# Stage-one tile pipeline: x loads, tile stores, the sort's partition exchanges, and the q/k normalisation on GpSimd

A Trainium2 kernel in raw Bass, reviewed for correctness before it was run.

## The reference

~~~python
import numpy as np
import jax
import jax.numpy as jnp
def _softmax(x, axis=-1):
    return jax.nn.softmax(x, axis=axis)
def _gelu(x):
    return jax.nn.gelu(x, approximate=True)
def _silu(x):
    return jax.nn.silu(x)
def _sigmoid(x):
    return jax.nn.sigmoid(x)
def _layernorm(x, axis=-1, eps=1e-05):
    m = jnp.mean(x, axis=axis, keepdims=True)
    v = jnp.var(x, axis=axis, keepdims=True)
    return (x - m) / jnp.sqrt(v + eps)
def _scatter_add(tgt, idx, src, axis=0):
    return tgt.at[idx].add(src)
def _segment_sum(src, seg, n):
    return jax.ops.segment_sum(src, seg, n)
kernel_name = 'mk_gps_d1_gnn_r8_0aa927'
def setup_inputs(seed: int=0):
    np.random.seed(seed)
    _w = jnp.asarray
    def _rec_inputs():
        import jax
        import jax.numpy as jnp
        _gk = jax.random.key(seed)
        x = -0.0003713 + 1 * jax.random.normal(jax.random.fold_in(_gk, 1), (6250, 256), jnp.float32)
        src = jax.random.randint(jax.random.fold_in(_gk, 2), (200000,), 0, 6250, jnp.int32)
        dst = jnp.minimum((6250 * jax.random.uniform(jax.random.fold_in(_gk, 3), (200000,)) ** 2.0).astype(jnp.int32), 49999)
        _o = jnp.argsort(dst, stable=True)
        src = src[_o]
        dst = dst[_o]
        return (x, src, dst)
    x, src, dst = _rec_inputs()
    def _L0_gnn_setup():
        import jax, jax.numpy as jnp
        import numpy as np
        N = 6250
        E = 50000
        IN_CH = 256
        HEADS = 4
        OUT_CH = 64
        HID = HEADS * OUT_CH
        ALPHA = 0.2
        LN_EPS = 1e-05
        key = jax.random.key(seed)
        ks = jax.random.split(key, 8)
        h = jax.random.normal(ks[0], (N, IN_CH), dtype=jnp.float32)
        edge_row = jax.random.randint(ks[1], (E,), 0, N, dtype=jnp.int32)
        edge_col = jax.random.randint(ks[2], (E,), 0, N, dtype=jnp.int32)
        def xavier(k, shape, fan_in, fan_out):
            lim = np.sqrt(6.0 / (fan_in + fan_out)).astype(np.float32)
            return jax.random.uniform(k, shape, jnp.float32, -lim, lim)
        W = xavier(ks[3], (IN_CH, HID), IN_CH, HID)
        attn_fc = xavier(ks[4], (HEADS, 2 * OUT_CH), 2 * OUT_CH, 1)
        ln_gamma = jnp.ones((HID,), jnp.float32)
        ln_beta = jnp.zeros((HID,), jnp.float32)
        ffn_w = xavier(ks[5], (HID, HID), HID, HID)
        ffn_b = jnp.zeros((HID,), jnp.float32)
        return {'h': h, 'edge_row': edge_row, 'edge_col': edge_col, 'W': W, 'attn_fc': attn_fc, 'ln_gamma': ln_gamma, 'ln_beta': ln_beta, 'ffn_w': ffn_w, 'ffn_b': ffn_b}
    _L0_gnn_all = _L0_gnn_setup()
    _L0_gnn_in = {k: v for k, v in _L0_gnn_all.items() if k in ('W', 'attn_fc', 'ln_gamma', 'ln_beta', 'ffn_w', 'ffn_b')}
    del _L0_gnn_all
    def _L0_mix_setup():
        import jax, jax.numpy as jnp
        import numpy as np
        A, Bc, Cc = (0.5, 1.0, 1.0)
        H = 8
        EPS = 1e-12
        def _normalize(t):
            n = jnp.linalg.norm(t, axis=-1, keepdims=True)
            return t / jnp.maximum(n, EPS)
        key = jax.random.key(seed)
        ks = jax.random.split(key, 5)
        B, N, C = (8, 256, 256)
        D = C // H
        x = jax.random.normal(ks[0], (B, N, C), dtype=jnp.float32)
        Wqkv = jax.random.normal(ks[1], (3 * H * D, C), dtype=jnp.float32) * 0.02
        bqkv = jnp.zeros((3 * H * D,), dtype=jnp.float32)
        Wproj = jax.random.normal(ks[2], (C, H * D), dtype=jnp.float32) * 0.02
        bproj = jnp.zeros((C,), dtype=jnp.float32)
        temperature = jnp.ones((1, H, 1, 1), dtype=jnp.float32)
        return {'x': x, 'Wqkv': Wqkv, 'bqkv': bqkv, 'Wproj': Wproj, 'bproj': bproj, 'temperature': temperature}
    _L0_mix_all = _L0_mix_setup()
    _L0_mix_in = {k: v for k, v in _L0_mix_all.items() if k in ('Wqkv', 'bqkv', 'Wproj', 'bproj', 'temperature')}
    del _L0_mix_all
    def _L0_ffn_setup():
        import jax, jax.numpy as jnp
        import numpy as np
        E = 8
        K = 2
        D = 256
        H = 512
        DOUT = 256
        EPS = 1e-05
        key = jax.random.key(seed)
        ks = jax.random.split(key, 9)
        s = 0.02
        return {'x': jax.random.normal(ks[0], (4, 1024, D), jnp.float32), 'gamma': 1.0 + 0.05 * jax.random.normal(ks[1], (D,), jnp.float32), 'beta': 0.05 * jax.random.normal(ks[2], (D,), jnp.float32), 'Wr': 0.01 * jax.random.normal(ks[3], (D, E), jnp.float32), 'br': jnp.zeros((E,), jnp.float32), 'W1': s * jax.random.normal(ks[4], (E, D, H), jnp.float32), 'b1': s * jax.random.normal(ks[5], (E, H), jnp.float32), 'W2': s * jax.random.normal(ks[6], (E, H, DOUT), jnp.float32), 'b2': s * jax.random.normal(ks[7], (E, DOUT), jnp.float32)}
    _L0_ffn_all = _L0_ffn_setup()
    _L0_ffn_in = {k: v for k, v in _L0_ffn_all.items() if k in ('gamma', 'beta', 'Wr', 'br', 'W1', 'b1', 'W2', 'b2')}
    del _L0_ffn_all
    return {'x': x, 'src': src, 'dst': dst, 'L0_gnn_W': _L0_gnn_in['W'], 'L0_gnn_attn_fc': _L0_gnn_in['attn_fc'], 'L0_gnn_ln_gamma': _L0_gnn_in['ln_gamma'], 'L0_gnn_ln_beta': _L0_gnn_in['ln_beta'], 'L0_gnn_ffn_w': _L0_gnn_in['ffn_w'], 'L0_gnn_ffn_b': _L0_gnn_in['ffn_b'], 'L0_mix_Wqkv': _L0_mix_in['Wqkv'], 'L0_mix_bqkv': _L0_mix_in['bqkv'], 'L0_mix_Wproj': _L0_mix_in['Wproj'], 'L0_mix_bproj': _L0_mix_in['bproj'], 'L0_mix_temperature': _L0_mix_in['temperature'], 'L0_ffn_gamma': _L0_ffn_in['gamma'], 'L0_ffn_beta': _L0_ffn_in['beta'], 'L0_ffn_Wr': _L0_ffn_in['Wr'], 'L0_ffn_br': _L0_ffn_in['br'], 'L0_ffn_W1': _L0_ffn_in['W1'], 'L0_ffn_b1': _L0_ffn_in['b1'], 'L0_ffn_W2': _L0_ffn_in['W2'], 'L0_ffn_b2': _L0_ffn_in['b2']}
def reference(x, src, dst, L0_gnn_W, L0_gnn_attn_fc, L0_gnn_ln_gamma, L0_gnn_ln_beta, L0_gnn_ffn_w, L0_gnn_ffn_b, L0_mix_Wqkv, L0_mix_bqkv, L0_mix_Wproj, L0_mix_bproj, L0_mix_temperature, L0_ffn_gamma, L0_ffn_beta, L0_ffn_Wr, L0_ffn_br, L0_ffn_W1, L0_ffn_b1, L0_ffn_W2, L0_ffn_b2):
    import jax
    import jax.numpy as jnp
    def _L0_gnn_ref(h, edge_row, edge_col, W, attn_fc, ln_gamma, ln_beta, ffn_w, ffn_b):
        import jax, jax.numpy as jnp
        import numpy as np
        N = 6250
        E = 50000
        IN_CH = 256
        HEADS = 4
        OUT_CH = 64
        HID = HEADS * OUT_CH
        ALPHA = 0.2
        LN_EPS = 1e-05
        Wh = (h @ W).reshape(N, HEADS, OUT_CH)
        Wh_i = Wh[edge_row]
        Wh_j = Wh[edge_col]
        a_src = attn_fc[:, :OUT_CH]
        a_dst = attn_fc[:, OUT_CH:]
        e = jnp.einsum('ehd,hd->eh', Wh_i, a_src) + jnp.einsum('ehd,hd->eh', Wh_j, a_dst)
        e = jax.nn.leaky_relu(e, negative_slope=ALPHA)
        e = jnp.exp(e - jnp.max(e, axis=0, keepdims=True))
        e_sum = jax.ops.segment_sum(e, edge_row, num_segments=N)
        alpha = e / (e_sum[edge_row] + 1e-15)
        h_new = jax.ops.segment_sum(Wh_j * alpha[..., None], edge_row, num_segments=N)
        h_new = h_new.reshape(N, HID) + Wh.reshape(N, HID)
        mu = jnp.mean(h_new, axis=-1, keepdims=True)
        var = jnp.var(h_new, axis=-1, keepdims=True)
        h_new = (h_new - mu) * jax.lax.rsqrt(var + LN_EPS) * ln_gamma + ln_beta
        return jax.nn.relu(h_new @ ffn_w + ffn_b)
    def _L0_mix_ref(x, Wqkv, bqkv, Wproj, bproj, temperature):
        import jax, jax.numpy as jnp
        import numpy as np
        A, Bc, Cc = (0.5, 1.0, 1.0)
        H = 8
        EPS = 1e-12
        def _normalize(t):
            n = jnp.linalg.norm(t, axis=-1, keepdims=True)
            return t / jnp.maximum(n, EPS)
        B, N, C = x.shape
        D = C // H
        scale = float(D) ** 0.25
        qkv = (x @ Wqkv.T + bqkv).reshape(B, N, 3, H, D)
        qkv = jnp.transpose(qkv, (2, 0, 3, 1, 4))
        q, k, v = (qkv[0], qkv[1], qkv[2])
        q = q * scale
        v1 = jnp.concatenate([jnp.ones((B, H, N, 1), dtype=v.dtype), v], axis=-1)
        qn = _normalize(q) * (scale * temperature)
        kn = _normalize(k) * scale
        vN = v1 / N
        kv_mod = jnp.einsum('bhni,bhnj,bhne->bhije', kn, kn, vN)
        kv = jnp.einsum('bhnd,bhne->bhde', kn, vN)
        vsum = jnp.sum(vN, axis=-2)[:, :, None, :]
        y = A * jnp.einsum('bhni,bhnj,bhije->bhne', qn, qn, kv_mod) + scale ** 2 * Bc * jnp.einsum('bhnd,bhde->bhne', qn, kv) + scale ** 4 * Cc * vsum
        y_norm, y = (y[..., :1], y[..., 1:])
        y = y / y_norm
        out = jnp.transpose(y, (0, 2, 1, 3)).reshape(B, N, H * D)
        return out @ Wproj.T + bproj
    def _L0_ffn_ref(x, gamma, beta, Wr, br, W1, b1, W2, b2):
        import jax, jax.numpy as jnp
        import numpy as np
        E = 8
        K = 2
        D = 256
        H = 512
        DOUT = 256
        EPS = 1e-05
        mu = jnp.mean(x, axis=-1, keepdims=True)
        var = jnp.mean(jnp.square(x - mu), axis=-1, keepdims=True)
        xn = (x - mu) * jax.lax.rsqrt(var + EPS) * gamma + beta
        logits = jnp.einsum('bsd,de->bse', xn, Wr) + br
        top_vals, top_idx = jax.lax.top_k(logits, K)
        w = jax.nn.softmax(top_vals, axis=-1)
        w_full = jnp.einsum('bsk,bske->bse', w, jax.nn.one_hot(top_idx, E, dtype=w.dtype))
        y = jnp.zeros(x.shape[:-1] + (DOUT,), x.dtype)
        for e in range(E):
            h = jax.nn.gelu(jnp.einsum('bsd,dh->bsh', xn, W1[e]) + b1[e], approximate=False)
            y_e = jnp.einsum('bsh,hd->bsd', h, W2[e]) + b2[e]
            y = y + y_e * w_full[..., e, None]
        return y
    xn = _layernorm(x, axis=-1)
    x = x + _L0_gnn_ref(xn, src, dst, L0_gnn_W, L0_gnn_attn_fc, L0_gnn_ln_gamma, L0_gnn_ln_beta, L0_gnn_ffn_w, L0_gnn_ffn_b) + _L0_mix_ref(xn[None], L0_mix_Wqkv, L0_mix_bqkv, L0_mix_Wproj, L0_mix_bproj, L0_mix_temperature)[0]
    x = x + _L0_ffn_ref(_layernorm(x, axis=-1)[None], L0_ffn_gamma, L0_ffn_beta, L0_ffn_Wr, L0_ffn_br, L0_ffn_W1, L0_ffn_b1, L0_ffn_W2, L0_ffn_b2)[0]
    return x
_drawn_inputs = setup_inputs
def setup_inputs(seed=0):
    import zlib
    import numpy as np
    out = dict(_drawn_inputs(seed))
    spreads = {'L0_gnn_ln_gamma': (1.0, 0.2),
     'L0_gnn_ln_beta': (0.0, 0.1),
     'L0_gnn_ffn_b': (0.0, 0.1),
     'L0_mix_bqkv': (0.0, 0.325),
     'L0_mix_bproj': (0.0, 0.1),
     'L0_mix_temperature': (1.0, 0.6),
     'L0_ffn_br': (0.0, 0.1)}
    factors = {'L0_mix_Wqkv': 8.0,
     'L0_ffn_gamma': 7.748,
     'L0_ffn_beta': 6.211,
     'L0_ffn_b1': 8.0,
     'L0_ffn_b2': 5.192}
    for name, (base, spread) in spreads.items():
        noise = np.random.default_rng([zlib.crc32(name.encode()), seed]).standard_normal(out[name].shape)
        drawn = base * np.exp(spread * noise) if base else spread * noise
        out[name] = jnp.asarray(drawn.astype(out[name].dtype))
    for name, factor in factors.items():
        out[name] = (out[name] * factor).astype(out[name].dtype)
    return out
~~~

## The kernel before

This version passed the check below.

Parts that the change does not touch are left out, as marked.

~~~python
import math
from contextlib import ExitStack
import numpy as np
import concourse.bass as bass
from concourse import mybir
F32 = mybir.dt.float32
I32 = mybir.dt.int32
BF16 = mybir.dt.bfloat16
ALU = mybir.AluOpType
ACT = mybir.ActivationFunctionType
AX = mybir.AxisListType
P = 128
N = 6250
C = 256
E = 200000
NT = -(-N // P)
NP = NT * P
LAST = N - (NT - 1) * P
GH, GD = 4, 64
TW = C + GH
MH, MD = 8, 32
V1 = MD + 1
XD = MD + MD // 2
PAIRS = MH // 2
KVW = 2 * XD + 2 * V1
QUAD = (MD // 2 + 1) * MD
FEAT = QUAD + MD + 1
FCH = -(-FEAT // P)
FTAIL = FEAT - (FCH - 1) * P
XE, HID = 8, 512
GT = 7
NG = NT // GT
TOK = GT * P
SEQ = 11
KEYS = 1 << SEQ
LEVELS = SEQ + 7
ROWBITS = 13
KEYTOP = 0x08000000
PADKEY = KEYTOP | ((1 << ROWBITS) - 1) << ROWBITS
EP = 125
EF = E // EP
U = 4
GE = U * P
NGR = -(-E // GE)
STEPS = -(-(NGR + NT - 1) // 4) * 4
LAPS = STEPS // 4
AGT = STEPS - NGR + 1
PLAN = 512
BIG = float(2.0 ** 100)
LN_EPS = 1e-5
SCALE = float(MD) ** 0.25
WIDTH1 = C + 2 * GH
S1_LOADS = 8 + 2 * GH
S4_LOADS = 10
class At:
    def __init__(self, lap, slot, per):
        self.lap, self.slot, self.per = lap, slot, per
    @property
    def n(self):
        return self.lap * self.per + self.slot
    def __add__(self, d):
        s = self.slot + d
        return At(self.lap + s // self.per, s % self.per, self.per)
    def fixed(self):
        return isinstance(self.lap, int)
    def inside(self, end):
        return not self.fixed() or self.n < end
    def after(self, n):
        return not self.fixed() or self.n >= n
class Order:
    def __init__(self, engine, sem, idle=None):
        self.engine, self.sem, self.idle, self.count = engine, sem, idle, 0
    def mark(self, instruction):
        instruction.then_inc(self.sem, 1)
        self.count = self.count + 1
    def settle(self):
        self.engine.wait_ge(self.sem, self.count)
        if self.idle is not None:
            self.engine.sem_inc(self.idle, 1)
    def then(self, instruction):
        self.mark(instruction)
        self.settle()
    def laps(self, lap, base, per):
        self.count = base + lap * per
def build(nc, t):
    ctx = ExitStack()
    with ctx:
        _build(nc, t, ctx)
def _build(nc, t, ctx):
    def sb(name, shape, dt=F32):
        return ctx.enter_context(nc.sbuf_tensor(name, shape, dt))
    def sem(name):
        return ctx.enter_context(nc.semaphore(name))
    def over(ap, pattern, offset=0):
        return bass.AP(ap.tensor, ap.offset + offset, [list(ap.ap[0])] + [list(x) for x in pattern])
    table = nc.dram_tensor("table", [NP, TW], F32).ap()
    q_dram = nc.dram_tensor("q_dram", [NP, MH * XD], F32).ap()
    kv_dram = nc.dram_tensor("kv_dram", [NP, PAIRS, KVW], F32).ap()
    mix_dram = nc.dram_tensor("mix_dram", [NP, C], F32).ap()
    sorted_dram = nc.dram_tensor("sorted_dram", [P * KEYS // GE, GE], I32).ap()
# ... lines 101 to 108 left out
    OHT = sb("OHT", [P, 4, U, P], BF16)
# ... lines 110 to 117 left out
    dsp = sb("dsp", [P, 64])
    kvm = sb("kvm", [P, MH, FCH, V1])
    col_step = sb("col_step", [P, PLAN, U], I32)
    row_step = sb("row_step", [P, PLAN, U])
# ... lines 122 to 125 left out
    def carve(*shape, at=None):
        size = int(np.prod(shape))
        start = used[0] if at is None else at
        if at is None:
            used[0] += size
# ... lines 131 to 141 left out
    w_qk = carve(2, 2 * C)
    w_v = carve(2, MH * V1)
    w_h = carve(2, WIDTH1)
    wt = carve(2, C)
    a_blk = carve(2, 2 * GH)
    b_qk = carve(2 * C)
    b_v = carve(MH * V1)
    fac = carve(2 * MH)
    xb = carve(2, C)
    xn = carve(2, C)
    xnT = carve(2, 2, P)
    junk = carve(2, C)
    qk = carve(2, 2 * C)
    sq = carve(2, 2 * C)
    qs = carve(2, MH * XD)
    kvs = carve(2, PAIRS, KVW)
    whs = carve(2, TW)
    small = carve(2, 48)
    half = carve(2 * MH)
    plan = carve(4, GE)
    planf = carve(2, 4, GE)
# ... lines 163 to 168 left out
    G = carve(4, U, TW)
    Gw = carve(2, U, TW)
    OH = carve(4, U, P)
    eb = carve(2, 3, U * GH)
    feat = carve(2, 2, FEAT)
    unit_in = carve(4, KVW)
    kvT = carve(FEAT)
    ysT = carve(4 * P)
    featT = carve(2, 2 * FCH, P)
    ysb = carve(C)
    yrec = carve(MH)
    yT = carve(2, P)
    mixo = carve(C)
# ... lines 182 to 213 left out
    pbank = [ctx.enter_context(nc.psum_tensor(f"bank{i}", [P, 512], F32)) for i in range(8)]
    s_const = sem("s_const")
    s_w = sem("s_w")
    s_edges_in = sem("s_edges_in")
    s_vconst = sem("s_vconst")
    s_prep = sem("s_prep")
    s_prep_done = sem("s_prep_done")
    x_loaded = [sem(f"x_loaded{i}") for i in range(2)]
    stats_done = sem("stats_done")
    xn_done = sem("xn_done")
    xt_made = sem("xt_made")
    xt_copied = sem("xt_copied")
# ... lines 226 to 232 left out
    s_swap = sem("s_swap")
    s_swap_ask = sem("s_swap_ask")
    s_sorted = sem("s_sorted")
    s_sorted_out = sem("s_sorted_out")
# ... lines 237 to 292 left out
    rexp_ask = sem("rexp_ask")
    rexp_done = sem("rexp_done")
    eps_ask = sem("eps_ask")
    eps_done = sem("eps_done")
    h_made = sem("h_made")
    h_copied = sem("h_copied")
    ye_made = sem("ye_made")
    ye_done = sem("ye_done")
    out_ready = sem("out_ready")
    out_stored = sem("out_stored")
    out_last = sem("out_last")
    x4_ask = sem("x4_ask")
    kv_parts = sem("kv_parts")
    wfull_ready = sem("wfull_ready")
    wt_made = sem("wt_made")
    wt_copied = sem("wt_copied")
    b2_made = sem("b2_made")
    b2_done = sem("b2_done")
    KL = -(-NT // 4)
    LAPS_K = PAIRS * KL
    assert NT % 4 == 1 and LAPS_K + NT < LAPS - 1
    def alone(engine, s, value):
        engine.wait_ge(s, value)
        engine.sem_inc(idle, 1)
    block = ctx.enter_context(nc.Block())
    @block.sync
    def _(sp):
        sp.wait_ge(s_vconst, 1)
        sp.dma_start(key[0][0:EP, 0:EF].bitcast(I32), t["src"].rearrange("(p f) -> p f", p=EP)).then_inc(s_edges_in, 16)
        sp.dma_start(key[1][0:EP, 0:EF].bitcast(I32), t["dst"].rearrange("(p f) -> p f", p=EP)).then_inc(s_edges_in, 16)
        def load_x(a):
            if a.after(2):
                sp.wait_ge(xn_done, a.n - 1)
            if a.fixed() and a.n == NT - 1:
                sp.dma_start(xb[0:LAST, a.slot, :], t["x"][(NT - 1) * P:N, :]).then_inc(x_loaded[a.slot], 16)
            else:
                sp.dma_start(xb[:, a.slot, :], t["x"][bass.ds(a.n * P, P), :]).then_inc(x_loaded[a.slot], 16)
        def store_tile(a):
            rows = bass.ds(a.n * P, P)
            sp.wait_ge(proj_copied, a.n + 1)
            sp.dma_start(table[rows, :], whs[:, a.slot, :]).then_inc(st_out[a.slot], 16)
            sp.wait_ge(qkn_done, a.n + 1)
            sp.dma_start(q_dram[rows, :], qs[:, a.slot, :]).then_inc(st_out[a.slot], 16)
            sp.dma_start(kv_dram[rows, :, :], kvs[:, a.slot, :, :]).then_inc(st_out[a.slot], 16)
        def both(a):
            if a.inside(NT - 2):
                load_x(a + 2)
            store_tile(a)
        sp.wait_ge(s_const, 2)
        load_x(At(0, 0, 2))
        load_x(At(0, 1, 2))
        both(At(0, 0, 2))
        both(At(0, 1, 2))
        with sp.Fori(1, NT // 2 - 1) as i:
            both(At(i, 0, 2))
            both(At(i, 1, 2))
        for n in range(NT - 3, NT):
            both(At(n // 2, n % 2, 2))
        n = 0
        for bit in (5, 6, 5):
            n += 1
            sp.wait_ge(s_swap_ask, n)
            w = 32 << (bit - 5)
            for p0 in range(0, P, 2 * w):
                sp.dma_start(key[1][p0:p0 + w, :], key[0][p0 + w:p0 + 2 * w, :]).then_inc(s_swap, 16)
                sp.dma_start(key[1][p0 + w:p0 + 2 * w, :], key[0][p0:p0 + w, :]).then_inc(s_swap, 16)
        sp.wait_ge(s_sorted, 1)
        sp.dma_start(sorted_dram.rearrange("(p g) e -> p (g e)", p=P), key[0][:, :].bitcast(I32)).then_inc(s_sorted_out, 16)
        sp.wait_ge(s_sorted_out, 16)
        sp.dma_start(firsts[0:1, :].bitcast(I32), sorted_dram[0:NGR, 0:1].rearrange("g e -> e g"), allow_slow_non_contiguous=True).then_inc(s_firsts, 16)
        for i in range(2):
            sp.wait_ge(st_out[i], 48 * ((NT + 1 - i) // 2))
        sp.wait_ge(s_plan, 1)
        sp.dma_start(w_proj[:, :, :], t["WprojT"].rearrange("(c p) n -> p c n", p=P)).then_inc(s_w3, 16)
        sp.dma_start(b_proj[0:1, :], t["bproj"].rearrange("(a n) -> a n", a=1)).then_inc(s_w3, 16)
        def load_k(pair, j, s):
            if isinstance(j, int) and j == 0:
                if pair:
                    sp.wait_ge(kv_parts, NT * pair)
            else:
                sp.wait_ge(kv_parts, NT * pair + 4 * j + s - 3)
            sp.dma_start(unit_in[:, s, :], kv_dram[bass.ds((4 * j + s) * P, P), pair, :]).then_inc(unit_loaded[s], 16)
        def load_q(q, s):
            if isinstance(q, int) and q == 0:
                sp.wait_ge(kv_parts, NT * PAIRS)
            else:
                sp.wait_ge(feat_done, NT * PAIRS + 4 * q + s - 3)
            sp.dma_start(unit_in[:, s, 0:2 * XD], q_dram[bass.ds(q * P, P), s * 2 * XD:(s + 1) * 2 * XD]).then_inc(unit_loaded[s], 16)
        def store_mix(q):
            sp.wait_ge(mix_copied, q + 1)
            sp.dma_start(mix_dram[bass.ds(q * P, P), :], mixo[:, :]).then_inc(mix_stored, 16)
        for pair in range(PAIRS):
            for s in range(4):
                load_k(pair, 0, s)
            with sp.Fori(1, KL - 1) as j:
                for s in range(4):
                    load_k(pair, j, s)
# ... lines 390 to 392 left out
        for s in range(4):
            load_q(1, s)
        with sp.Fori(2, NT) as q:
            for s in range(4):
                load_q(q, s)
# ... lines 398 to 415 left out
        def loads(a):
            g = a.n
            rows = bass.ds(g * TOK, TOK)
            if a.after(1):
                sp.wait_ge(b2_done, GT * g)
            sp.dma_start(gb[:, :, :], table[rows, 0:C].rearrange("(a p) n -> p a n", p=P)).then_inc(g_loaded, 16)
            sp.wait_ge(x4_ask, 2 * g + 1)
            full = (GT - 1) * P
            if a.fixed() and g == NG - 1:
                sp.dma_start(gb[:, 0:GT - 1, :], t["x"][g * TOK:g * TOK + full, :].rearrange("(a p) n -> p a n", p=P)).then_inc(x4_loaded, 16)
                sp.dma_start(gb[0:LAST, GT - 1, :], t["x"][g * TOK + full:N, :]).then_inc(x4_loaded, 16)
            else:
                sp.dma_start(gb[:, 0:GT - 1, :], t["x"][bass.ds(g * TOK, full), :].rearrange("(a p) n -> p a n", p=P)).then_inc(x4_loaded, 16)
                sp.dma_start(gb[:, GT - 1, :], t["x"][bass.ds(g * TOK + full, P), :]).then_inc(x4_loaded, 16)
            sp.wait_ge(x4_ask, 2 * g + 2)
            sp.dma_start(gc[:, :, :], mix_dram[rows, :].rearrange("(a p) n -> p a n", p=P)).then_inc(g_loaded, 16)
        def store_out(a):
            sp.wait_ge(out_ready, a.n + 1)
            sp.dma_start(t["out"][bass.ds(a.n * TOK, TOK), :].rearrange("(a p) n -> p a n", p=P), ga[a.slot][:, :, :]).then_inc(out_stored, 16)
        loads(At(0, 0, 2))
        for n in range(NG - 1):
# ... lines 437 to 440 left out
        sp.dma_start(t["out"][g * TOK:g * TOK + full, :].rearrange("(a p) n -> p a n", p=P), ga[g % 2][:, 0:GT - 1, :]).then_inc(out_last, 16)
        sp.dma_start(t["out"][g * TOK + full:N, :], ga[g % 2][0:LAST, GT - 1, :]).then_inc(out_last, 16)
        sp.wait_ge(out_last, 32)
        sp.wait_ge(out_stored, 16 * (NG - 1))
    @block.gpsimd
    def _(pool):
# ... lines 447 to 453 left out
        o.settle()
        o.then(pool.memset(xb[96:P, 0, :], 0.0))
        o.mark(pool.memset(half[:, :], -0.5))
        o.mark(pool.memset(w_v[:, :, :], 0.0))
        o.mark(pool.memset(b_v[0:1, :], 1.0))
        o.mark(pool.memset(a_blk[:, :, :], 0.0))
        o.settle()
        o.mark(pool.memset(last_row[:, LAST:P], 0.0))
        o.mark(pool.iota(iota_f[:], pattern=[[1, P]], base=0, channel_multiplier=0,
                         allow_small_or_imprecise_dtypes=True))
# ... lines 464 to 470 left out
        o.settle()
        pool.sem_inc(s_const, 2)
        n = 0
        for dst, src in (
# ... lines 475 to 477 left out
            (b_qk[0:1, :], t["bqkv"][0:2 * C].rearrange("(a n) -> a n", a=1)),
            (b_v[0:1, :].rearrange("p (h e) -> p h e", h=MH)[:, :, 1:V1],
             t["bqkv"][2 * C:3 * C].rearrange("(a h e) -> a h e", a=1, h=MH)),
            (fac[:, 0:MH], t["temp"].partition_broadcast(P)),
        ):
            pool.dma_start(dst, src).then_inc(s_w, 16)
            n += 1
        for c in range(2):
            pool.dma_start(w_v[:, c, :].rearrange("p (h e) -> p h e", h=MH)[:, :, 1:V1],
                           t["WqkvT"][c * P:(c + 1) * P, 2 * C:3 * C].rearrange("p (h e) -> p h e", h=MH)).then_inc(s_w, 16)
            n += 1
        for h in range(GH):
# ... lines 490 to 493 left out
        pool.wait_ge(s_w, 16 * n)
        o.then(pool.tensor_scalar(fac[:, 0:MH], fac[:, 0:MH], SCALE * SCALE, None, ALU.mult))
        o.then(pool.memset(fac[:, MH:2 * MH], SCALE))
        def normalise_x(a):
            s = a.slot
            v = small[:, s, :]
            alone(pool, stats_done, a.n + 1)
            o.then(pool.tensor_scalar(v[:, 2:3], v[:, 1:2], 1.0 / C, LN_EPS, ALU.mult, ALU.add))
            o.then(pool.tensor_tensor(v[:, 3:4], v[:, 2:3], half[:, 0:1], ALU.pow))
            if a.after(2):
                alone(pool, xt_made, a.n - 1)
            pool.tensor_scalar(xn[:, s, :], xb[:, s, :], v[:, 0:1], v[:, 3:4], ALU.add, ALU.mult).then_inc(xn_done, 1)
        def normalise_qk(a):
            s = a.slot
            v = small[:, s, :]
            alone(pool, proj_copied, a.n + 1)
            q3 = sq[:, s, :].rearrange("p (h d) -> p h d", d=MD)
            w = MD // 2
            while w > 1:
                o.then(pool.tensor_tensor(q3[:, :, 0:w], q3[:, :, 0:w], q3[:, :, w:2 * w], ALU.add))
                w //= 2
            r = v[:, 16:32]
            o.then(pool.tensor_tensor(r, q3[:, :, 0], q3[:, :, 1], ALU.add))
            o.mark(pool.tensor_scalar(r[:, 0:MH], r[:, 0:MH], SCALE * SCALE, 1e-24, ALU.mult, ALU.max))
            o.mark(pool.tensor_scalar(r[:, MH:2 * MH], r[:, MH:2 * MH], 1e-24, None, ALU.max))
            o.settle()
            o.then(pool.tensor_tensor(v[:, 32:48], r, half[:, :], ALU.pow))
            o.then(pool.tensor_tensor(r, v[:, 32:48], fac[:, :], ALU.mult))
            if a.after(2):
                pool.wait_ge(st_out[s], 48 * (a.lap))
            rb = r.unsqueeze(2).to_broadcast([P, 2 * MH, MD])
            q2 = qs[:, s, :].rearrange("p (h d) -> p h d", d=XD)
            k2 = over(kvs[:, s, 0, :], [[KVW, PAIRS], [XD, 2], [1, MD]])
            k2x = over(kvs[:, s, 0, :], [[KVW, PAIRS], [XD, 2], [1, XD - MD]], MD)
            o.mark(pool.tensor_tensor(q2[:, :, 0:MD], qk[:, s, 0:C].rearrange("p (h d) -> p h d", d=MD), rb[:, 0:MH, :], ALU.mult))
            o.mark(pool.tensor_tensor(k2, qk[:, s, C:2 * C].rearrange("p (a b d) -> p a b d", a=PAIRS, b=2),
                                      rb[:, MH:2 * MH, :].rearrange("p (a b) d -> p a b d", a=PAIRS), ALU.mult))
            o.settle()
            o.mark(pool.tensor_copy(q2[:, :, MD:XD], q2[:, :, 0:XD - MD]))
            o.mark(pool.tensor_copy(k2x, over(kvs[:, s, 0, :], [[KVW, PAIRS], [XD, 2], [1, XD - MD]])))
            o.settle()
            pool.sem_inc(qkn_done, 1)
        def tile1(a):
            if a.inside(NT - 2):
                normalise_x(a + 2)
            normalise_qk(a)
        PER = 15
        normalise_x(At(0, 0, 2))
        normalise_x(At(0, 1, 2))
        tile1(At(0, 0, 2))
        tile1(At(0, 1, 2))
        base = o.count
        with pool.Fori(1, NT // 2 - 1) as i:
            o.laps(i - 1, base, 2 * PER)
            tile1(At(i, 0, 2))
            tile1(At(i, 1, 2))
        o.count = base + 2 * PER * (NT // 2 - 2)
        for n in range(NT - 3, NT):
            tile1(At(n // 2, n % 2, 2))
        pool.wait_ge(s_dmax, 1)
        pool.partition_all_reduce(dmax[:], mxs[:], P, bass.bass_isa.ReduceOp.max).then_inc(s_dmax_all, 1)
        pool.wait_ge(s_pidx, 1)
        for b in range(4):
            pool.indirect_dma_start(plan[:, b, :].bitcast(I32), None, sorted_dram,
                                    bass.IndirectOffsetOnAxis(ap=pidx[:, b:b + 1], axis=0)).then_inc(s_pgather, 16)
        pool.wait_ge(s_plan, 1)
        pool.wait_ge(s_rowtab, 1)
        for i in range(2):
            pool.wait_ge(st_out[i], 48 * ((NT + 1 - i) // 2))
        def take_index(k):
            if k.after(4):
                alone(pool, gathered[k.slot], 16 * U * k.lap)
            pool.tensor_copy(ixbuf[:, k.slot, :].bitcast(I32), col_step[:, bass.ds(k.n, 1), :].rearrange("p a u -> p (a u)")).then_inc(idx_ready, 1)
        def gather(k):
            if (k + 1).inside(STEPS):
                take_index(k + 1)
            if k.after(4):
                pool.wait_ge(gw_done, k.n - 3)
            alone(pool, idx_ready, k.n + 1)
            for u in range(U):
                pool.indirect_dma_start(G[:, k.slot, u, :], None, table,
                                        bass.IndirectOffsetOnAxis(ap=ixbuf[:, k.slot, u:u + 1].bitcast(I32), axis=0)
                                        ).then_inc(gathered[k.slot], 16)
        take_index(At(0, 0, 4))
        for s in range(4):
            gather(At(0, s, 4))
        with pool.Fori(1, LAPS - 1) as i:
            for s in range(4):
                gather(At(i, s, 4))
        for s in range(4):
            gather(At(LAPS - 1, s, 4))
        pool.wait_ge(s_edges_end, 1)
        pool.partition_all_reduce(mxs[:], dmax[:], P, bass.bass_isa.ReduceOp.max).then_inc(s_mall, 1)
        pool.memset(dsp[:, 16:32], -0.5).then_inc(s_mall, 1)
        pool.wait_ge(s_mall, 2)
        with pool.Fori(0, 3 * NG) as i:
            pool.wait_ge(var_ready, i + 1)
            pool.tensor_tensor(rs[:, :], mv[:, :, 1], dsp[:, 16:16 + GT], ALU.pow).then_inc(rstd_ready, 1)
    @block.scalar
    def _(act):
        o = Order(act, aord_s)
        act.wait_ge(s_prep, 1)
        act.activation(w_h[:, :, C:WIDTH1], pbank[0][:, 0:4 * GH].rearrange("p (c n) -> p c n", c=2), ACT.Copy).then_inc(s_prep_done, 1)
        def stats(a):
            s = a.slot
            act.wait_ge(x_loaded[s], 16 * (a.lap + 1))
            if a.after(2):
                act.wait_ge(xn_done, a.n - 1)
            o.then(act.activation(junk[:, 0, :], xb[:, s, :], ACT.Copy, scale=-1.0 / C, accum_out=small[:, s, 0:1]))
            act.activation(junk[:, 1, :], xb[:, s, :], ACT.Square, bias=small[:, s, 0:1],
                           accum_out=small[:, s, 1:2]).then_inc(stats_done, 1)
            act.wait_ge(stats_done, a.n + 1)
        def copy_xt(a):
            s = a.slot
            act.wait_ge(xt_made, a.n + 1)
            if a.after(2):
                act.wait_ge(proj_made, a.n - 1)
            act.activation(xnT[:, s, :, :].rearrange("p c n -> p (c n)"), pbank[0 + s][:, 0:2 * P], ACT.Copy).then_inc(xt_copied, 1)
        def copy_proj(a):
            s = a.slot
            act.wait_ge(proj_made, a.n + 1)
            if a.after(2):
                act.wait_ge(qkn_done, a.n - 1)
                act.wait_ge(st_out[s], 48 * a.lap)
            o.mark(act.activation(qk[:, s, :], pbank[2 + s][:, :], ACT.Copy))
            o.mark(act.activation(sq[:, s, :], pbank[2 + s][:, :], ACT.Square))
            o.mark(act.activation(kvs[:, s, :, 2 * XD:KVW], pbank[4 + s][:, 0:MH * V1].rearrange("p (a e) -> p a e", a=PAIRS), ACT.Copy))
            o.mark(act.activation(whs[:, s, :], pbank[6 + s][:, 0:TW], ACT.Copy))
            o.mark(act.activation(sd_tab[:, bass.ds(a.n, 1), :].rearrange("p a n -> p (a n)"), pbank[6 + s][:, C:WIDTH1], ACT.Copy))
            o.settle()
            act.sem_inc(proj_copied, 1)
        def tile1(a):
            if a.inside(NT - 2):
                stats(a + 2)
            if a.inside(NT - 1):
                copy_xt(a + 1)
            copy_proj(a)
        PER = 6
        stats(At(0, 0, 2))
        stats(At(0, 1, 2))
        copy_xt(At(0, 0, 2))
        tile1(At(0, 0, 2))
        tile1(At(0, 1, 2))
        base = o.count
        with act.Fori(1, NT // 2 - 1) as i:
            o.laps(i - 1, base, 2 * PER)
            tile1(At(i, 0, 2))
            tile1(At(i, 1, 2))
        o.count = base + 2 * PER * (NT // 2 - 2)
        for n in range(NT - 3, NT):
            tile1(At(n // 2, n % 2, 2))
        act.wait_ge(s_plan, 1)
        act.wait_ge(s_rowtab, 1)
        def copy_oht(k):
            s = k.slot
            if k.after(4):
                act.wait_ge(s_made, k.n - 3)
            i = act.value_load(istep[0:1, bass.ds(k.n, 1)], min_val=0, max_val=AGT - 1)
            o.mark(act.activation(rowt[:, s, :], row_pl[:, bass.ds(i, 1), :, :].rearrange("p a b n -> p (a b n)"), ACT.Copy))
            act.wait_ge(oht_made, k.n + 1)
            o.mark(act.activation(OHT[:, s, :, :].rearrange("p u n -> p (u n)"), pbank[0][:, :], ACT.Copy))
            o.settle()
            act.sem_inc(oht_copied, 1)
        def exps(k):
            act.wait_ge(z_done, k.n + 1)
            if k.after(2):
                act.wait_ge(agg_made, k.n - 1)
            act.activation(Gw[:, k.slot % 2, :, C:TW], eb[:, k.slot % 2, 2, :].rearrange("p (u h) -> p u h", u=U), ACT.Exp).then_inc(w_done, 1)
        def lap(i, mode="", q=None):
            for s in range(4):
                k = At(i, s, 4)
                if (k + 2).inside(STEPS):
                    copy_oht(k + 2)
                if mode == "q" and s == 0 and not (isinstance(q, int) and q == 0):
                    copy_yst(q - 1)
                if (k + 1).inside(STEPS):
                    exps(k + 1)
                if mode == "q":
                    q_part(q, s)
        def copy_yt():
# ... lines 674 to 685 left out
        def q_part(q, s):
            first = isinstance(q, int) and q == 0
            for j in range(3):
                n = 12 * q + 3 * s + j
                act.wait_ge(ft_made, n + 1)
                if j == 0 and (not first or s >= 2):
                    act.wait_ge(y_made, 4 * q + s - 1)
                lo, w = 4 * j, min(4, 2 * FCH - 4 * j)
                act.activation(featT[:, s % 2, lo:lo + w, :].rearrange("p c n -> p (c n)"),
                               pbank[3 + j][:, 0:w * P], ACT.Copy).then_inc(ft_copied, 1)
            if not first and s == 2:
                act.wait_ge(yt_made, q)
                copy_yt()
            if not first and s == 3:
                copy_mix(q - 1)
        copy_oht(At(0, 0, 4))
        copy_oht(At(0, 1, 4))
        exps(At(0, 0, 4))
        PER = 8
        for pair in range(PAIRS):
            l0 = pair * KL
            lap(l0)
            base = o.count
            with act.Fori(l0 + 1, l0 + KL - 1) as i:
                o.laps(i - (l0 + 1), base, PER)
                lap(i)
            o.count = base + PER * (KL - 2)
            lap(l0 + KL - 1)
            act.wait_ge(kv_parts, NT * (pair + 1))
# ... lines 715 to 720 left out
        lap(LAPS_K, "q", 0)
        base = o.count
        with act.Fori(LAPS_K + 1, LAPS_K + NT) as i:
            o.laps(i - (LAPS_K + 1), base, PER + 2)
            lap(i, "q", i - LAPS_K)
        o.count = base + (PER + 2) * (NT - 1)
        copy_yst(NT - 1)
        act.wait_ge(yt_made, NT)
        copy_yt()
        copy_mix(NT - 1)
        base = o.count
        with act.Fori(LAPS_K + NT, LAPS - 1) as i:
            o.laps(i - (LAPS_K + NT), base, PER)
            lap(i)
        o.count = base + PER * (LAPS - 1 - LAPS_K - NT)
        lap(LAPS - 1)
        act.wait_ge(w_done, STEPS)
# ... lines 738 to 762 left out
        def experts(a, ahead=True):
            for e in range(XE):
                if ahead:
                    prepare(a + 1, e)
                for c in range(4):
                    for hf in range(2):
                        n = (a.n * XE + e) * 8 + 2 * c + hf
                        act.wait_ge(h_made, n + 1)
                        if c == 0 and hf == 0 and (e or a.after(1)):
                            act.wait_ge(ye_made, (a.n * XE + e) * GT)
                        act.activation(hT[:, c, hf * (TOK // 2):(hf + 1) * (TOK // 2)], pbank[4 + (2 * c + hf) % 2][:, 0:TOK // 2],
                                       ACT.Gelu, bias=b1[:, e, c:c + 1]).then_inc(h_copied, 1)
                if ahead and e == 6:
                    exp_router(a + 1)
        for part in range(XE):
# ... lines 778 to 780 left out
        experts(At(0, 1, 2))
        base = o.count
        with act.Fori(1, (NG - 1) // 2) as i:
            o.laps(i - 1, base, 2 * 16)
            experts(At(i, 0, 2))
# ... lines 786 to 788 left out
    def _(dve):
# ... lines 790 to 793 left out
        dve.sem_inc(s_vconst, 1)
        dve.wait_ge(s_const, 2)
        o.mark(dve.memset(pc[:, 0:1], 1.0))
        o.settle()
        for j in range(7):
            o.then(dve.tensor_scalar(flipi[:, 0:1], flip[:, 0:1].bitcast(I32), j, 1, ALU.logical_shift_right, ALU.bitwise_and))
            o.then(dve.tensor_copy(pc[:, 10:11], flipi[:, 0:1]))
            o.then(dve.tensor_scalar(pc[:, 1 + j:2 + j], pc[:, 10:11], -2.0, 1.0, ALU.mult, ALU.add))
        o.mark(dve.memset(pc[:, 8:9], 1.0))
        o.settle()
        o.then(dve.tensor_tensor(pc[:, 16:24], pc[:, 1:9], pc[:, 0:8], ALU.mult))
        dve.wait_ge(s_edges_in, 32)
        k0 = key[0][0:EP, 0:EF].bitcast(I32)
# ... lines 807 to 809 left out
        cur = 0
        def compare(bit, updown):
            nonlocal cur
            a, b = key[cur][:, :], key[1 - cur][:, :]
            d = 1 << bit
            if updown is None:
                pat = [[2 * d, KEYS // (2 * d)], [1, d]]
                runs = [(0, pat, False)]
            else:
                blk = 1 << updown
                pat = [[2 * blk, KEYS // (2 * blk)], [2 * d, blk // (2 * d)], [1, d]]
                runs = [(0, pat, False), (blk, pat, True)]
            for off, pat, down in runs:
                lo, hi = over(a, pat, off), over(a, pat, off + d)
                o.mark(dve.tensor_tensor(over(b, pat, off), lo, hi, ALU.max if down else ALU.min))
                o.mark(dve.tensor_tensor(over(b, pat, off + d), lo, hi, ALU.min if down else ALU.max))
            o.settle()
            cur = 1 - cur
# ... lines 828 to 831 left out
        for m in range(1, SEQ):
            for bit in range(m - 1, -1, -1):
                compare(bit, m)
        swaps = dmas = 0
        for m in range(SEQ, LEVELS + 1):
            if m == 17 or m == 18:
                dst = 0
            else:
                dst = 1 - cur
            o.then(dve.tensor_scalar(key[dst][:, :], key[cur][:, :], pc[:, 16 + m - SEQ:17 + m - SEQ], None, ALU.mult))
            cur = dst
            for bit in range(m - SEQ - 1, 4, -1):
                assert cur == 0
                swaps += 1
                w = 32 << (bit - 5)
                dmas += P // w
                dve.sem_inc(s_swap_ask, 1)
                dve.wait_ge(s_swap, 16 * dmas)
                for p0 in range(0, P, 32):
                    op = ALU.max if p0 & w else ALU.min
                    o.mark(dve.tensor_tensor(key[0][p0:p0 + 32, :], key[0][p0:p0 + 32, :], key[1][p0:p0 + 32, :], op))
                o.settle()
            if m > SEQ:
                swap32()
                for bit in range(min(m - SEQ - 1, 4), -1, -1):
                    compare(bit, None)
                swap32()
            for bit in range(SEQ - 1, -1, -1):
                compare(bit, None)
        if cur == 1:
            o.then(dve.tensor_copy(key[0][:, :], key[1][:, :]))
        dve.sem_inc(s_sorted, 1)
        dve.wait_ge(proj_copied, NT)
        o.then(dve.tensor_reduce(mxs[:], sd_tab[:, 0:NT - 1, 0:GH].rearrange("p t h -> p h t"), AX.X, ALU.max))
        o.then(dve.tensor_tensor(mxs[0:LAST, :], mxs[0:LAST, :], sd_tab[0:LAST, NT - 1, 0:GH], ALU.max))
        dve.sem_inc(s_dmax, 1)
        dve.wait_ge(s_firsts, 16)
# ... lines 869 to 879 left out
        o.then(dve.tensor_tensor(pc[:, 4:8], dsp[:, 0:4], pc[:, 0:4], ALU.subtract))
        o.then(dve.tensor_scalar(pc[:, 8:12], pc[:, 4:8], float(P), None, ALU.mult))
        o.then(dve.tensor_scalar(pc[:, 4:8], pc[:, 4:8], float(AGT - 1), None, ALU.min))
        dve.sem_inc(s_pidx, 1)
# ... lines 884 to 899 left out
        for part in range(2):
            for b in range(4):
                n = 4 * part + b
                dve.wait_ge(s_pT, n + 1)
                src = pbank[n % 4][:, :].rearrange("p (u k) -> p k u", u=U)
                dst = (row_step if part else col_step)[:, b * P:(b + 1) * P, :]
                dve.tensor_copy(dst, src).then_inc(s_pTc, 1)
        dve.wait_ge(s_pT, 9)
# ... lines 908 to 965 left out
        def weigh(k):
# ... lines 967 to 969 left out
            dve.tensor_tensor(Gw[:, h, :, 0:C].rearrange("p u (h d) -> p u h d", h=GH),
                              G[:, s, :, 0:C].rearrange("p u (h d) -> p u h d", h=GH), over_h, ALU.mult).then_inc(gw_done, 1)
        def add(k):
            i = dve.value_load(istep[0:1, bass.ds(k.n, 1)], min_val=0, max_val=AGT - 1)
# ... lines 974 to 998 left out
        def q_features(q, s):
            def used():
                if isinstance(q, int) and q == 0 and s < 2:
                    dve.wait_ge(kv_parts, NT * PAIRS)
                else:
                    dve.wait_ge(ft_made, 3 * (4 * q + s - 1))
# ... lines 1005 to 1037 left out
        STEP = 4
# ... lines 1039 to 1166 left out
        def experts(a, ahead=True):
            y = ga[a.slot]
            for e in range(XE):
                if ahead:
                    prepare(a + 1, e)
                for j in range(GT):
# ... lines 1173 to 1178 left out
                    dve.scalar_tensor_tensor(y[:, j, :], pbank[6 + (e * GT + j) % 2][:, 0:C], wfull[a.slot][:, j, e:e + 1], y[:, j, :],
                                             ALU.mult, ALU.add).then_inc(ye_done, 1)
                if ahead and e == 6:
                    router_weights(a + 1)
# ... lines 1183 to 1200 left out
    def _(pe):
        pe.wait_ge(s_const, 2)
        pe.wait_ge(s_w, 16 * S1_LOADS)
        for m in range(2):
# ... lines 1205 to 1208 left out
        def transpose_x(a):
            s = a.slot
            pe.wait_ge(xn_done, a.n + 1)
            if a.after(2):
                pe.wait_ge(xt_copied, a.n - 1)
# ... lines 1214 to 1309 left out
        def ft_part(q, s):
            first = isinstance(q, int) and q == 0
            pe.wait_ge(feat_done, NT * PAIRS + 4 * q + s + 1)
            for j in range(3):
                n = 12 * q + 3 * s + j
# ... lines 1315 to 1372 left out
        for pair in range(PAIRS):
# ... lines 1374 to 1379 left out
            kv_turn(pair)
        pe.wait_ge(kvc_copied, 2 * PAIRS)
        pe.wait_ge(s_w3, 32)
        lap(LAPS_K, q_extra(0), lambda s: ft_part(0, s))
# ... lines 1384 to 1449 left out
        def experts(a, ahead=True):
            x = xT[a.slot]
            for e in range(XE):
# ... lines 1453 to 1466 left out
                for j in range(GT):
                    n = (a.n * XE + e) * GT + j
                    pe.wait_ge(h_copied, (a.n * XE + e + 1) * 8 - (1 if (j + 1) * P <= TOK // 2 else 0))
                    if e or j >= 2 or a.after(1):
                        pe.wait_ge(ye_done, n - 1)
# ... lines 1472 to 1485 left out
INPUTS = ("x", "src", "dst", "W", "WT", "attn_fc", "ln_gamma", "ln_beta", "ffn_w", "ffn_b", "WqkvT", "bqkv",
          "WprojT", "bproj", "temp", "gamma", "beta", "Wr", "br", "W1", "b1p", "W2", "b2")
def kernel(**inputs):
# ... lines 1489 to 1500 left out
    for name in INPUTS:
        a = _np.ascontiguousarray(laid[name])
        arrays["in_" + name] = a
        t[name] = nc.dram_tensor("in_" + name, a.shape, mybir.dt.from_np(a.dtype), kind="ExternalInput").ap()
    t["out"] = nc.dram_tensor("out", (N, C), F32, kind="ExternalOutput").ap()
# ... lines 1506 to 1509 left out
~~~

## The change

The change shortens the first stage, in which each tile is normalised and projected while the vector engine sorts the edges. The x loads move from the sync queue to the scalar queue and run up to three tiles ahead. The sync queue can then serve the sort's first partition exchange after tile 39 instead of after every store. On GpSimd, the repeated head columns of q and k are computed straight from the projection instead of copied from the first product, which removes one wait per tile.

~~~diff
--- before.py
+++ after.py
@@ -46,8 +46,9 @@
 LAPS = STEPS // 4
 AGT = STEPS - NGR + 1
 PLAN = 512
 BIG = float(2.0 ** 100)
+SWAP1 = NT // 12 * 10
 LN_EPS = 1e-5
 SCALE = float(MD) ** 0.25
 WIDTH1 = C + 2 * GH
 S1_LOADS = 8 + 2 * GH
@@ -319,44 +320,35 @@
     def _(sp):
         sp.wait_ge(s_vconst, 1)
         sp.dma_start(key[0][0:EP, 0:EF].bitcast(I32), t["src"].rearrange("(p f) -> p f", p=EP)).then_inc(s_edges_in, 16)
         sp.dma_start(key[1][0:EP, 0:EF].bitcast(I32), t["dst"].rearrange("(p f) -> p f", p=EP)).then_inc(s_edges_in, 16)
-        def load_x(a):
-            if a.after(2):
-                sp.wait_ge(xn_done, a.n - 1)
-            if a.fixed() and a.n == NT - 1:
-                sp.dma_start(xb[0:LAST, a.slot, :], t["x"][(NT - 1) * P:N, :]).then_inc(x_loaded[a.slot], 16)
-            else:
-                sp.dma_start(xb[:, a.slot, :], t["x"][bass.ds(a.n * P, P), :]).then_inc(x_loaded[a.slot], 16)
         def store_tile(a):
             rows = bass.ds(a.n * P, P)
             sp.wait_ge(proj_copied, a.n + 1)
             sp.dma_start(table[rows, :], whs[:, a.slot, :]).then_inc(st_out[a.slot], 16)
             sp.wait_ge(qkn_done, a.n + 1)
             sp.dma_start(q_dram[rows, :], qs[:, a.slot, :]).then_inc(st_out[a.slot], 16)
             sp.dma_start(kv_dram[rows, :, :], kvs[:, a.slot, :, :]).then_inc(st_out[a.slot], 16)
-        def both(a):
-            if a.inside(NT - 2):
-                load_x(a + 2)
-            store_tile(a)
-        sp.wait_ge(s_const, 2)
-        load_x(At(0, 0, 2))
-        load_x(At(0, 1, 2))
-        both(At(0, 0, 2))
-        both(At(0, 1, 2))
-        with sp.Fori(1, NT // 2 - 1) as i:
-            both(At(i, 0, 2))
-            both(At(i, 1, 2))
-        for n in range(NT - 3, NT):
-            both(At(n // 2, n % 2, 2))
-        n = 0
-        for bit in (5, 6, 5):
-            n += 1
-            sp.wait_ge(s_swap_ask, n)
+        def stores(first, end):
+            with sp.Fori(first // 2, end // 2) as i:
+                store_tile(At(i, 0, 2))
+                store_tile(At(i, 1, 2))
+        swaps = [0]
+        def swap(bit):
+            swaps[0] += 1
+            sp.wait_ge(s_swap_ask, swaps[0])
             w = 32 << (bit - 5)
             for p0 in range(0, P, 2 * w):
                 sp.dma_start(key[1][p0:p0 + w, :], key[0][p0 + w:p0 + 2 * w, :]).then_inc(s_swap, 16)
                 sp.dma_start(key[1][p0 + w:p0 + 2 * w, :], key[0][p0:p0 + w, :]).then_inc(s_swap, 16)
+        store_tile(At(0, 0, 2))
+        store_tile(At(0, 1, 2))
+        stores(2, SWAP1)
+        swap(5)
+        stores(SWAP1, NT - 1)
+        store_tile(At(NT // 2, 0, 2))
+        swap(6)
+        swap(5)
         sp.wait_ge(s_sorted, 1)
         sp.dma_start(sorted_dram.rearrange("(p g) e -> p (g e)", p=P), key[0][:, :].bitcast(I32)).then_inc(s_sorted_out, 16)
         sp.wait_ge(s_sorted_out, 16)
         sp.dma_start(firsts[0:1, :].bitcast(I32), sorted_dram[0:NGR, 0:1].rearrange("g e -> e g"), allow_slow_non_contiguous=True).then_inc(s_firsts, 16)
@@ -524,21 +516,23 @@
             rb = r.unsqueeze(2).to_broadcast([P, 2 * MH, MD])
             q2 = qs[:, s, :].rearrange("p (h d) -> p h d", d=XD)
             k2 = over(kvs[:, s, 0, :], [[KVW, PAIRS], [XD, 2], [1, MD]])
             k2x = over(kvs[:, s, 0, :], [[KVW, PAIRS], [XD, 2], [1, XD - MD]], MD)
-            o.mark(pool.tensor_tensor(q2[:, :, 0:MD], qk[:, s, 0:C].rearrange("p (h d) -> p h d", d=MD), rb[:, 0:MH, :], ALU.mult))
-            o.mark(pool.tensor_tensor(k2, qk[:, s, C:2 * C].rearrange("p (a b d) -> p a b d", a=PAIRS, b=2),
-                                      rb[:, MH:2 * MH, :].rearrange("p (a b) d -> p a b d", a=PAIRS), ALU.mult))
-            o.settle()
-            o.mark(pool.tensor_copy(q2[:, :, MD:XD], q2[:, :, 0:XD - MD]))
-            o.mark(pool.tensor_copy(k2x, over(kvs[:, s, 0, :], [[KVW, PAIRS], [XD, 2], [1, XD - MD]])))
+            x = XD - MD
+            q4, k4 = (qk[:, s, i * C:(i + 1) * C].rearrange("p (h d) -> p h d", d=MD) for i in range(2))
+            rk = rb[:, MH:2 * MH, :]
+            o.mark(pool.tensor_tensor(q2[:, :, 0:MD], q4, rb[:, 0:MH, :], ALU.mult))
+            o.mark(pool.tensor_tensor(q2[:, :, MD:XD], q4[:, :, 0:x], rb[:, 0:MH, 0:x], ALU.mult))
+            o.mark(pool.tensor_tensor(k2, k4.rearrange("p (a b) d -> p a b d", a=PAIRS), rk.rearrange("p (a b) d -> p a b d", a=PAIRS), ALU.mult))
+            o.mark(pool.tensor_tensor(k2x, k4[:, :, 0:x].rearrange("p (a b) d -> p a b d", a=PAIRS),
+                                      rk[:, :, 0:x].rearrange("p (a b) d -> p a b d", a=PAIRS), ALU.mult))
             o.settle()
             pool.sem_inc(qkn_done, 1)
         def tile1(a):
             if a.inside(NT - 2):
                 normalise_x(a + 2)
             normalise_qk(a)
-        PER = 15
+        PER = 14
         normalise_x(At(0, 0, 2))
         normalise_x(At(0, 1, 2))
         tile1(At(0, 0, 2))
         tile1(At(0, 1, 2))
@@ -593,8 +587,15 @@
     def _(act):
         o = Order(act, aord_s)
         act.wait_ge(s_prep, 1)
         act.activation(w_h[:, :, C:WIDTH1], pbank[0][:, 0:4 * GH].rearrange("p (c n) -> p c n", c=2), ACT.Copy).then_inc(s_prep_done, 1)
+        def load_x(a):
+            if a.after(2):
+                act.wait_ge(xn_done, a.n - 1)
+            if a.fixed() and a.n == NT - 1:
+                act.dma_start(xb[0:LAST, a.slot, :], t["x"][(NT - 1) * P:N, :]).then_inc(x_loaded[a.slot], 16)
+            else:
+                act.dma_start(xb[:, a.slot, :], t["x"][bass.ds(a.n * P, P), :]).then_inc(x_loaded[a.slot], 16)
         def stats(a):
             s = a.slot
             act.wait_ge(x_loaded[s], 16 * (a.lap + 1))
             if a.after(2):
@@ -622,26 +623,32 @@
             o.mark(act.activation(sd_tab[:, bass.ds(a.n, 1), :].rearrange("p a n -> p (a n)"), pbank[6 + s][:, C:WIDTH1], ACT.Copy))
             o.settle()
             act.sem_inc(proj_copied, 1)
         def tile1(a):
+            if a.inside(NT - 3):
+                load_x(a + 3)
             if a.inside(NT - 2):
                 stats(a + 2)
             if a.inside(NT - 1):
                 copy_xt(a + 1)
             copy_proj(a)
         PER = 6
+        act.wait_ge(s_const, 2)
+        load_x(At(0, 0, 2))
+        load_x(At(0, 1, 2))
         stats(At(0, 0, 2))
         stats(At(0, 1, 2))
+        load_x(At(1, 0, 2))
         copy_xt(At(0, 0, 2))
         tile1(At(0, 0, 2))
         tile1(At(0, 1, 2))
         base = o.count
-        with act.Fori(1, NT // 2 - 1) as i:
+        with act.Fori(1, NT // 2 - 2) as i:
             o.laps(i - 1, base, 2 * PER)
             tile1(At(i, 0, 2))
             tile1(At(i, 1, 2))
-        o.count = base + 2 * PER * (NT // 2 - 2)
-        for n in range(NT - 3, NT):
+        o.count = base + 2 * PER * (NT // 2 - 3)
+        for n in range(NT - 5, NT):
             tile1(At(n // 2, n % 2, 2))
         act.wait_ge(s_plan, 1)
         act.wait_ge(s_rowtab, 1)
         def copy_oht(k):
~~~

## The check

The check is the build for the chip, then a run in the instruction-level simulator with its race detector on. The run must end, and the outputs must be finite and agree with the reference within bounds. The ways it can end:

A. it passes
B. a data race: two accesses to the same memory (SBUF, PSUM or DRAM) that nothing orders, a PSUM bank conflict among them
C. a semaphore race: a wait that different increments can meet, or an increment or clear that is not ordered with a wait and can change what the wait sees
D. deadlock or hang: instructions wait on each other for ever, whether the build finds the cycle, the simulator stops, or the run times out
E. NaN or inf turns up in an output or on the way
F. wrong values: finite, but they differ from the reference by more than the check allows
G. a read of memory that was never written or still holds another tile's data, or an access out of bounds
H. the build refuses the kernel: no space, an operand or instruction that the hardware rules do not allow, or a check of the builder such as low-precision accumulation
I. the chip stops the program with an error

## The review, before the run

**Sync queue.** NT = 49, so SWAP1 = 40. Stores cover tiles 0 and 1, then `Fori(1, 20)` covers 2..39, `Fori(20, 24)` covers 40..47, and the last call stores 48. Each tile is stored once, so `st_out` still gains 48 per tile.

The exchanges keep the order 5, 6, 5. Their 4, 2 and 4 DMAs match the vector engine's cumulative `dmas`. While SP waits in `swap(5)`, the tile pipeline can stall on `st_out`. Apart from its own `settle()` waits, the visible sort code waits only on `s_const`, `s_edges_in` and `s_swap`, so it reaches the request and no cycle closes.

**x loads on the scalar queue.** The memset of `xb[96:P, 0, :]` is ordered by the new `act.wait_ge(s_const, 2)`. Loads 0, 1 and 2 are in the prologue, and tile `a` loads `a + 3` while `a < 46`, so loads reach 48.

The loop `Fori(1, 22)` covers tiles 2..43 and its largest load is 46, a full tile. The partial load 48 comes from fixed tile 45. Reuse of `xb` waits for `xn_done >= a.n - 1`, and both stats passes of the older tile have already been waited for. One load at most is in flight per `x_loaded` semaphore.

`load_x(a+3)` needs `normalise_x(a+1)`. That needs `stats(a+1)` and the transpose of `a-1`, both reachable before ACT's `tile1(a)`, so there is no deadlock. ACT's count is right: 6 marks per tile, 21 laps, `2 * PER * (NT // 2 - 3)`.

**GpSimd operands.** `q2[:, :, MD:XD]` and `k2x` are disjoint from `q2[:, :, 0:MD]` and `k2`, and all four products read only `qk` and `r`. Dropping the middle `settle()` is sound. Shapes agree at [P, 8, 16] and [P, 4, 2, 16]. Repeating the product gives the same values as the copy.

**GpSimd count: the least trusted place.** `PER` goes from 15 to 14. Marks per `tile1`:
- `normalise_x`: 2 `o.then`.
- Halving loop, w = 16, 8, 4, 2: 4.
- The final add into `r`: 1.
- The two scalings of `r`: 2.
- The pow and the multiply by `fac`: 2.
- The four products: 4.

That is 15. The old code also had four marks at the end (two products, two copies). The edit removed a `settle()`, which does not count, and no mark.

In the loop, `o.laps(i - 1, base, 2 * PER)` sets the count to base + 28(i-1), while the semaphore really stands at base + 30(i-1). Lap 1 is correct. At lap 2 the semaphore is already base + 30 and the count restarts at base + 28.

The first `o.then` writes `v[:, 2:3]` and waits for base + 29, which is already met. The next instruction, `pool.tensor_tensor(v[:, 3:4], v[:, 2:3], half[:, 0:1], ALU.pow)`, reads `v[:, 2:3]` with nothing ordering it behind that write. Its own wait, base + 30, is also already met, so the `tensor_scalar` into `xn` can read `v[:, 3:4]` early.

The deficit grows by 2 per lap and reaches 42 in lap 22. After the loop, `base + 2 * PER * (NT // 2 - 2)` gives 616 against a true 660, so the fixed tiles run 44 short.

The error leaves the engine too. The last `settle()` no longer covers the four products, so `pool.sem_inc(qkn_done, 1)` can release SP's stores of `qs` and `kvs` while those writes are in flight. The Trainium skill's PSUM page says a sequencer-only increment is not a completion signal; only that wait made it one.

Because the waits are too low, they pass rather than hang. The increments all come from GpSimd's own marks, and the value first waited for was settled a lap earlier. The first symptom is therefore an unordered access to `small`, not an ambiguous semaphore. Stale values would be a later consequence.

Chances: A 0.05, B 0.82, C 0.06, D 0.01, E 0.01, F 0.03, G 0.01, H 0.01, I 0.00.

Forecast: B

## The result

The version failed with a data race.

~~~text
RaceCondition: Single-core race (core 0)
READ(room) without proper synchronization with prior op WRITE(room) which is Pool instruction #109, but this READ is only synchronized with Pool instructions through #108.
Prior Instruction I-816 :  PL TensorScalarPtr out=[dt.float32@room_set+14186:[[30800, 128], [1, 1]]] in=[dt.float32@room_set+14185:[[30800, 128], [1, 1]], 0.00390625, 0.00001] op0=AluOpType.mult reverse0=False op1=AluOpType.add reverse1=False apply_transpose=False is_tensor_scalar_addr=False is_scalar_tensor_tensor=False is_tensor_tensor_scan=False negate_second_output=False  update:S[pool_order]++1
Current Instruction I-825 :  PL TensorTensor out=[dt.float32@room_set+14187:[[30800, 128], [1, 1]]] in=[dt.float32@room_set+14186:[[30800, 128], [1, 1]], dt.float32@room_set+14280:[[30800, 128], [1, 1]]] op=AluOpType.pow  update:S[pool_order]++1
~~~

## The repair

A later version passed the same check. Against the failing version:

~~~diff
--- before.py
+++ after.py
@@ -525,19 +525,19 @@
             o.mark(pool.tensor_tensor(k2, k4.rearrange("p (a b) d -> p a b d", a=PAIRS), rk.rearrange("p (a b) d -> p a b d", a=PAIRS), ALU.mult))
             o.mark(pool.tensor_tensor(k2x, k4[:, :, 0:x].rearrange("p (a b) d -> p a b d", a=PAIRS),
                                       rk[:, :, 0:x].rearrange("p (a b) d -> p a b d", a=PAIRS), ALU.mult))
             o.settle()
             pool.sem_inc(qkn_done, 1)
         def tile1(a):
             if a.inside(NT - 2):
                 normalise_x(a + 2)
             normalise_qk(a)
-        PER = 14
+        PER = 15
         normalise_x(At(0, 0, 2))
         normalise_x(At(0, 1, 2))
         tile1(At(0, 0, 2))
         tile1(At(0, 1, 2))
         base = o.count
         with pool.Fori(1, NT // 2 - 1) as i:
             o.laps(i - 1, base, 2 * PER)
             tile1(At(i, 0, 2))
             tile1(At(i, 1, 2))
~~~

## Why

**The fault.** `PER = 14` in the GpSimd block disagrees with the number of marks in one `tile1`. `Order.laps` uses it to set `self.count` at the top of each trip: `o.laps(i - 1, base, 2 * PER)`. Every `settle()` then waits for that count.

**Marks per tile.**
- `normalise_x`: 2.
- The halving loop, at w = 16, 8, 4 and 2: 4.
- The final add into `r`: 1.
- The two scalings of `r`: 2.
- The pow and the multiply by `fac`: 2.
- The products: 4.

The sum is 15. The old ending also had four marks, two products and two copies. The change replaced the copies with products and removed the `settle()` between the pairs. A `settle()` does not increment the order semaphore (`pool_order`), so the constant should have stayed at 15.

**Order of events.** The first trip (i = 1) starts at `base`, which is right, and ends with the semaphore at base + 30. The second trip (i = 2) resets the count to base + 28.

Its first `o.then` issues `tensor_scalar(v[:, 2:3], v[:, 1:2], 1.0 / C, LN_EPS, ...)` and waits for base + 29. The semaphore already stands at base + 30, so the wait says nothing about that write. The next instruction, `tensor_tensor(v[:, 3:4], v[:, 2:3], half[:, 0:1], ALU.pow)`, reads the result with no order behind it.

**The message.** The reported write computes `in * 0.00390625 + 0.00001`, which is 1/256 and `LN_EPS`. It writes offset 14186, and the reported pow reads 14186.

The pow's other operand, 14280, is `half[:, 0:1]`. `half` is carved directly after `small`, which holds 2 × 48 values, so `small` starts at 14184. Offset 14186 is therefore `v[:, 2:3]` of slot 0, the slot that the first tile of a trip normalises.

"only synchronized with Pool instructions through #108", with the write at #109, fits this count. The last valid wait was the one that closed the first trip, and the write is the next Pool instruction. The absolute number 109 cannot be rebuilt, because part of the GpSimd prelude is left out.

**Further reach, not run.** The shortfall grows by 2 per trip, to 42 in the last (i = 22). After the loop, `o.count = base + 2 * PER * (NT // 2 - 2)` gives base + 616 against a true base + 660. The `settle()` before `pool.sem_inc(qkn_done, 1)` is short as well. In the second trip the last two marks of each tile, its k products, are not covered. From the third trip none of a tile's four products is. The run stopped at the earlier access, so no message shows this.

**The repair.** Its one line, `PER = 15`, is a cure. The count at the top of each trip becomes base + 30(i − 1), and after the loop base + 660, equal to the real marks. Each wait again covers the instruction it follows. No ordering check is weakened.

The other edits stay in the version that passed: x loads on the scalar queue, interleaved partition exchanges, and four independent products with one `settle()`. None of them causes the failure by itself. The ACT constants (`PER = 6`, `NT // 2 - 3`) were already consistent.

## On a chip

For the reported pair the evidence does not settle it: the Trainium skill's GPSIMD Engine Reference describes stale reads when a different Q7 core wrote the partitions, and here each partition's value is written and read by the same core. Harm is possible at `pool.sem_inc(qkn_done, 1)`: the skill's PSUM page says a sequencer increment can fire while earlier engine work is in flight, so SP could store unfinished `qs` or `kvs` rows (not run).

## The review in hindsight

The forecast was right, and the deciding step was counting marks per `tile1` against the changed constant: "That is 15." It also saw why the edit misled: a removed `settle()` does not count. From there it named the second trip and the exact pair the tool printed, the write of `v[:, 2:3]` and the pow that reads it. It also gave the reason for a race rather than a hang: the waits are too low.

One sentence is too broad. "The last `settle()` no longer covers the four products" holds only from the third trip. In the second trip the count is short by 2, so only the last two marks are uncovered. This does not affect the forecast.

## What to carry to other kernels

When a loop body keeps a semaphore target as base plus trip times a constant, recount the increments in the body after every edit and compare them with the constant. Count the instructions that increment that semaphore; here a wait or a `settle()` does not. A constant that is too small leaves the first trip correct and shows from the second, where a wait is met by an earlier trip's increments, so check the second trip and the reset after the loop with numbers.
